# A change to a kernel

A Trainium2 kernel in raw Bass. Each change is traced through the code before it is run; then its result is given, and at the end why.

## The inputs

From the reference program:

~~~python
kernel_name = 'mk_dlrm_tower_d1_rec_r8_0ae9fb'
~~~

The reference program's inputs, by name, type and shape:

~~~text
dense_ctx: float32 [1024, 16]
ids: int32 [1024, 39]
tbl_0: float32 [12500, 16]
tbl_1: float32 [12500, 16]
tbl_2: float32 [1000, 16]
tbl_3: float32 [1000, 16]
tbl_4: float32 [12500, 16]
tbl_5: float32 [1250, 16]
tbl_6: float32 [125000, 16]
tbl_7: float32 [1250, 16]
tbl_8: float32 [1250, 16]
tbl_9: float32 [12500, 16]
tbl_10: float32 [1250, 16]
tbl_11: float32 [125000, 16]
tbl_12: float32 [125000, 16]
tbl_13: float32 [1000, 16]
tbl_14: float32 [12500, 16]
tbl_15: float32 [1250, 16]
tbl_16: float32 [1000, 16]
tbl_17: float32 [12500, 16]
tbl_18: float32 [1000, 16]
tbl_19: float32 [1250, 16]
tbl_20: float32 [12500, 16]
tbl_21: float32 [125000, 16]
tbl_22: float32 [1000, 16]
tbl_23: float32 [1000, 16]
tbl_24: float32 [125000, 16]
tbl_25: float32 [1250, 16]
tbl_26: float32 [125000, 16]
tbl_27: float32 [125000, 16]
tbl_28: float32 [1000, 16]
tbl_29: float32 [12500, 16]
tbl_30: float32 [12500, 16]
tbl_31: float32 [12500, 16]
tbl_32: float32 [1000, 16]
tbl_33: float32 [125000, 16]
tbl_34: float32 [12500, 16]
tbl_35: float32 [1000, 16]
tbl_36: float32 [12500, 16]
tbl_37: float32 [12500, 16]
tbl_38: float32 [12500, 16]
W_top1: float32 [400, 512]
b_top1: float32 [512]
W_top2: float32 [512, 256]
b_top2: float32 [256]
W_top3: float32 [256, 1]
L0_rec_W0: float32 [128, 1521]
L0_rec_b0: float32 [128]
L0_rec_W1: float32 [128, 4992]
L0_rec_b1: float32 [128]
L0_rec_W2: float32 [128, 4992]
L0_rec_b2: float32 [128]
~~~

## The kernel

This version passes the check below. Parts that the changes do not touch are left out, as marked.

~~~python
# ... lines 1 to 6 stand in the diff
def build_tower(nc, dense_ctx, ids, tables, W_top1, b_top1, W_top2, b_top2, W_top3, W0, b0, W1, b1, W2, b2, out):
    f32, f32r, i32 = mybir.dt.float32, mybir.dt.float32r, mybir.dt.int32
    ALU = mybir.AluOpType
    ACT = mybir.ActivationFunctionType
    AX = mybir.AxisListType
    BATCH = ids.shape[0]
    CHUNKS = BATCH // P
# ... lines 14 to 26 stand in the diff
    TILES = 2 * PAIR_TILES
    TILE = [(half, t) for half in range(2) for t in range(PAIR_TILES)]
    SLOT_BEFORE = [16 * sum(SHIFTS_OF[TILE[k][1]] for k in range(i % 2, i, 2)) for i in range(TILES + 2)]
    RING = 4
    SAMPLES_PER_G = P // D
    G_GROUPS = P // SAMPLES_PER_G
# ... lines 33 to 40 left out
    TERMS = [ACT_BEFORE[d][GROUPS] + 2 for d in range(D)]
# ... lines 42 to 44 left out
    def scaled(c, d, g):
        if d < 0:
            c, d = c - 1, d + D
        return (sum(len(a) for a in ACT_GROUPS) * c + sum(len(a) for a in ACT_GROUPS[:d])
                + sum(h <= g for h in ACT_GROUPS[d]))
    def summed(c, d, fields):
# ... lines 51 to 59 stand in the diff
    G_BEFORE_X0T = sum(at < X0T_AT[0] for at in G_AT)
    Z2_PLACES = ([(8, g) for g in (2, 3, 3, 4, 5, 5, 7, 9)]
# ... lines 62 to 64 left out
    H1_AT, H1_LATER = ((15, 2), (15, 5), (15, 8), (0, 1)), 3
    H1_OUT_AT = (1, 1)
# ... lines 67 to 104 stand in the diff
    with ctx:
        def sb(name, shape, dt=f32):
            return ctx.enter_context(nc.sbuf_tensor(name, shape, dt))
        def sem(name):
            return ctx.enter_context(nc.semaphore(name))
# ... lines 110 to 112 left out
        v_hi = sb("v_hi", [PER_TILE * FIELDS, PAIR_TILES, H], f32r)
        v_lo = sb("v_lo", [PER_TILE * FIELDS, PAIR_TILES, H], f32r)
# ... lines 115 to 119 left out
        b0_col = sb("b0_col", [P, 1])
# ... lines 121 to 124 left out
        ident = sb("ident", [P, P])
        own = sb("own", [P, SAMPLES_PER_G])
        ids_sb = sb("ids_sb", [P, CHUNKS, FIELDS], i32)
        idx = sb("idx", [P, FIELDS], i32)
        e_in = sb("e_in", [P, FIELDS, D])
        e_both = sb("e_both", [P, WRAPPED + FIELDS, D])
        e_mid = e_both[:, 0:WRAPPED, :]
        e_cur = e_both[:, WRAPPED:WRAPPED + FIELDS, :].rearrange("p f d -> p (f d)").rearrange(
            "p (d f) -> p d f", f=FIELDS)
        x0_t = sb("x0_t", [WRAPPED, COLS])
        x0_rep = sb("x0_rep", [PER_TILE * FIELDS, HALF])
        pairs = sb("pairs", [PER_TILE * FIELDS, 2, HALF])
        pairs_hi = sb("pairs_hi", [PER_TILE * FIELDS, 2, HALF], f32r)
        pairs_lo = sb("pairs_lo", [PER_TILE * FIELDS, 2, HALF], f32r)
        x1_hi = sb("x1_hi", [P, COLS], f32r)
        x1_lo = sb("x1_lo", [P, COLS], f32r)
        terms = sb("terms", [P, 2, H // 2, max(TERMS), 2])
        x2_s = sb("x2_s", [P, X2_SLOTS, H])
        x2_r = sb("x2_r", [P, G_GROUPS, H])
# ... lines 144 to 153 left out
        h1_sb = g_t[:, 4:4 + M1 // P, :]
# ... lines 155 to 176 stand in the diff
        x2_dram = nc.dram_tensor("x2_scratch", [D, P, H], f32, kind="Internal").ap()
        w0_in, w2_in, ids_in, dense_in, small_in, top_in = (
            sem(n) for n in ("w0_in", "w2_in", "ids_in", "dense_in", "small_in", "top_in"))
        w1_in = [sem(f"w1_in{i}") for i in range(-(-GROUPS // W1_PIECE))]
        consts_made, zeroed, own_made, e_cleared = (
            sem("consts_made"), sem("zeroed"), sem("own_made"), sem("e_cleared"))
        dense_cleared = sem("dense_cleared")
        bias_ps = sem("bias_ps")
        bias_sums, v_made = sem("bias_sums"), sem("v_made")
        setup_ps, setup_hi, setup_lo = sem("setup_ps"), sem("setup_hi"), sem("setup_lo")
        w2_ps, w2_ready = sem("w2_ps"), sem("w2_ready")
        idx_ready, gathered, e_mid_ready, e_cur_ready = (
# ... lines 189 to 195 stand in the diff
        y_group, act_group, dve_unit = sem("y_group"), sem("act_group"), sem("dve_unit")
        x2_done = sem("x2_done")
        x2_out = [sem(f"x2_out{i}") for i in range(2)]
        x2_in = sem("x2_in")
        dense_ps, dense_ready = sem("dense_ps"), sem("dense_ready")
# ... lines 201 to 219 left out
        def term(d, t):
            return terms[:, d % 2, :, t, :]
# ... lines 222 to 229 stand in the diff
                for c in range(2, CHUNKS - 2):
                    step(c, c % 2, layer1=True, following=True, previous=True, mlp=True, gathers=True)
            else:
                with eng.Fori(2, CHUNKS - 3, 2) as c:
                    step(c, 0, layer1=True, following=True, previous=True, mlp=True, gathers=True)
                    step(c + 1, 1, layer1=True, following=True, previous=True, mlp=True, gathers=True)
            step(CHUNKS - 2, 0, layer1=True, following=True, previous=True, mlp=True, gathers=False)
            step(CHUNKS - 1, 1, layer1=True, following=False, previous=True, mlp=True, gathers=False)
# ... lines 238 to 243 stand in the diff
        def w1_batch(q):
# ... lines 245 to 250 left out
        def _(sp):
# ... lines 252 to 268 left out
            def step(c, odd, layer1, following, previous, mlp, gathers):
# ... lines 270 to 289 stand in the diff
                    after(sp, x2_done, D * chunk + n * (q + 1))
                    after(sp, x2_in, 16 * chunk)
                    x = n * q % X2_SLOTS
                    sp.dma_start(x2_dram[n * q:n * (q + 1), :, :].rearrange("d b h -> b d h"),
                                 x2_s[:, x:x + n, :]).then_inc(x2_out[q % 2], 16)
# ... lines 295 to 313 left out
                if previous:
                    after(sp, dense_ps, c - 1)
                    sp.dma_start(dense_raw[:, :], dense_ctx[bass.ds((c - 1) * P, P), :]).then_inc(dense_in, 16)
                if layer1:
                    for i in range(PAIR_TILES + 1, TILES):
                        pair_tile(c, i)
                        if previous and i == X2_LAST_AFTER:
# ... lines 321 to 339 stand in the diff
                if layer1 and not following:
# ... lines 341 to 356 left out
            def tail():
                sp.wait_ge(y_ready, CHUNKS - 1)
                with nc.allow_non_contiguous_dma(reason="a thousand words off the partitions"):
# ... lines 360 to 390 stand in the diff
                    n = TILES * chunk + i
                    rows = ROWS_OF[t]
# ... lines 393 to 399 stand in the diff
                def lower_pairs(chunk, i):
                    n = TILES * chunk + i
                    rows = ROWS_OF[TILE[i][1]]
# ... lines 403 to 409 left out
                def make_block(g):
# ... lines 411 to 416 left out
                    nc.gpsimd.tensor_tensor(
                        blocks[:, g % BLOCK_SLOTS, 0:FIELDS, :],
                        xb[:, g, :].unsqueeze(2).to_broadcast(shape),
                        own[:, :].unsqueeze(1).to_broadcast(shape), ALU.mult).then_inc(block_made, 1)
                for d in range(D):
# ... lines 422 to 435 stand in the diff
                                make_block(r)
                    if layer1 and d == Z0_ADD_SLICE:
                        pool.wait_ge(z0_summed, 2 * (c + 1))
                        nc.gpsimd.tensor_tensor(z0[:, odd, :], z0_part[:, :], z0[:, odd, :],
                                                ALU.add).then_inc(z0_ready, 1)
                    if made:
# ... lines 442 to 448 stand in the diff
                batch = w1_batch(q)
                n = piece_width(q)
                act.wait_ge(setup_ps, batch + 1)
# ... lines 452 to 455 left out
            for q in range(SETUP_V):
                batch = v_batch(q)
                act.wait_ge(setup_ps, batch + 1)
                for i, t in enumerate(range(4 * q, min(4 * q + 4, PAIR_TILES))):
                    rows = ROWS_OF[t]
                    last = nc.scalar.activation(v_hi[0:rows, t, :], ring[0:rows, batch % RING, i * H:(i + 1) * H],
                                                ACT.Copy)
# ... lines 463 to 480 stand in the diff
                def copy_x0():
                    after(act, dve_unit, summed(c, 0, 0))
# ... lines 483 to 498 stand in the diff
                    nc.scalar.activation(
                        g_t[:, :, g * SAMPLES_PER_G:(g + 1) * SAMPLES_PER_G],
                        side[:, g % 2, 0:SAMPLES_PER_G * GCOLS].rearrange("p (j b) -> p j b", j=GCOLS),
# ... lines 502 to 511 stand in the diff
                    if following and layer1 and not previous and (d, g) in W2_OUT_AT:
# ... lines 513 to 515 left out
                        nc.scalar.activation(w2_t[:, BANK * q:BANK * q + n], side[:, q % 2, 0:n],
# ... lines 517 to 524 stand in the diff
                                             bias=b2_sum[:, 0:1]).then_inc(z2_ready, 1)
# ... lines 526 to 543 left out
                    if mlp and (d, g) == Y_OUT_AT:
                        after(act, y_ps, c - 1)
# ... lines 546 to 563 stand in the diff
                        act.wait_ge(e_mid_ready, c + 1)
# ... lines 565 to 580 left out
            def tail():
# ... lines 582 to 610 left out
                nc.scalar.activation(h2_sb[:, 0, :].rearrange("p (b g) -> p b g", g=G_GROUPS),
                                     by_group(l0_ps[:, 0:P]), ACT.Relu, bias=btop2[:, 0:1]).then_inc(h2_even, 1)
                act.wait_ge(y_ps, CHUNKS)
                nc.scalar.activation(y_row, side[0:1, 1, 0:P], ACT.Copy).then_inc(y_ready, 1)
# ... lines 615 to 621 stand in the diff
            nc.vector.memset(dense_t[:, :], 0.0).then_inc(dense_cleared, 1)
            nc.vector.memset(wtop1[:, 3, :], 0.0).then_inc(dense_cleared, 1)
            dve.wait_ge(consts_made, 1)
            nc.vector.tensor_reduce(own[:, :], ident[:, :].rearrange("p (d b) -> p b d", d=D), AX.X,
                                    ALU.add).then_inc(own_made, 1)
            dve.wait_ge(own_made, 1)
            for i in range(BLOCK_SLOTS):
# ... lines 629 to 635 stand in the diff
                    step40 = FIELDS + 1
                    n = i1 - i0
# ... lines 638 to 644 stand in the diff
            def w1_lower(q):
# ... lines 646 to 666 left out
            nc.vector.tensor_scalar(b0_sum[:, :], b0_col[:, :], float(D), None, ALU.mult).then_inc(bias_sums, 1)
            nc.vector.tensor_scalar(b2_sum[:, :], b2_col[:, :], float(D), None, ALU.mult).then_inc(bias_sums, 1)
# ... lines 669 to 681 stand in the diff
                    else:
                        after(dve, h1_ps, c - 1)
                    dst = z0_part[:, :] if half == 0 else z0[:, odd, :]
# ... lines 685 to 710 stand in the diff
                        after(dve, act_group, scaled(c, e, GROUPS - 1))
# ... lines 712 to 721 left out
                    if part == SUM_PARTS - 1:
# ... lines 723 to 735 stand in the diff
                        dve.wait_ge(e_mid_ready, c + 1)
# ... lines 737 to 771 left out
            def tail():
# ... lines 773 to 782 left out
                for m in range(1, M1 // P, 2):
                    dve.wait_ge(h1_part, m + 1)
                    nc.vector.tensor_scalar(h1_sb[:, m, :], ring[:, m, 0:P], btop1[:, m:m + 1], 0.0,
                                            ALU.add, ALU.max).then_inc(h1_odd, 1)
                dve.wait_ge(h2_ps, CHUNKS)
# ... lines 788 to 794 stand in the diff
            def bank_free(batch):
# ... lines 796 to 821 left out
            for m in range(M1 // P):
# ... lines 823 to 846 stand in the diff
                            continue
                        if j == 0:
                            after(pe, g_ready, G_GROUPS * c)
                            pe.wait_ge(w2_ready, GROUPS)
# ... lines 851 to 883 left out
                    if mlp and (d, g) == Y_AT:
                        after(pe, h2_ready, c - 1)
                        for k in range(M2 // P):
# ... lines 887 to 894 stand in the diff
                            after(pe, g_ready, G_GROUPS * (c - 1) + min(G_BEFORE_X0T - 1 + q, G_GROUPS))
# ... lines 896 to 920 left out
                    if following and layer1 and not previous and (d, g) in W2_AT:
# ... lines 922 to 926 left out
                        for i, j in enumerate(range(GROUP * q, min(GROUP * (q + 1), FIELDS))):
                            last = nc.tensor.transpose(side[:, q % 2, i * H:(i + 1) * H],
# ... lines 929 to 936 stand in the diff
                        after(pe, x1_hi_ready, k)
# ... lines 938 to 958 left out
            def tail():
# ... lines 960 to 1020 left out
                for k in range(M2 // P):
# ... lines 1022 to 1028 stand in the diff
def kernel(**inputs):
    import numpy as _np
# ... lines 1031 to 1045 left out
~~~

## The check

Each version is built for the chip and then run in the instruction-level simulator with its race detector on. The run must end, and the outputs must be finite and agree with the reference within bounds. A version can fail by a data race, a semaphore race, a deadlock, NaN or inf, wrong values, a read of memory that it has not written, or a refusal by the build. The simulator fills memory that was never written with NaN and refuses most reads of bytes that still belong to an earlier tile.

## Change 1, to the kernel above

~~~diff
--- before.py
+++ after.py
@@ -1,6 +1,7 @@
 import concourse.bass as bass
 from concourse import mybir
 from contextlib import ExitStack
+from collections import namedtuple
 FIELDS, D, H = 39, 16, 128
 P = 128
 TABLES = FIELDS
@@ -14,13 +15,14 @@
     COLS = D * P
     HALF = COLS // 2
     SHIFTS = FIELDS // 2 + 1
-    WRAPPED = FIELDS + SHIFTS - 1
+    WRAPPED = FIELDS + SHIFTS
     TURNED = max(WRAPPED, P // 2 + 1)
     PER_TILE = P // FIELDS
     PAIR_TILES = -(-SHIFTS // PER_TILE)
-    SHIFTS_OF = [min(PER_TILE, SHIFTS - PER_TILE * t) for t in range(PAIR_TILES)]
-    ROWS_OF = [n * FIELDS for n in SHIFTS_OF]
-    FIRST_SLOTS = 4
+    SHIFTS_OF = [PER_TILE] * PAIR_TILES
+    TILE_ROWS = PER_TILE * FIELDS
+    ROWS_OF = [TILE_ROWS] * PAIR_TILES
+    COPY_ROWS = FIELDS + PER_TILE * (PAIR_TILES - 1)
     BANK = 512
     GROUP = BANK // H
     GROUPS = -(-FIELDS // GROUP)
@@ -51,9 +53,8 @@
         if d < 0:
             c, d = c - 1, d + D
         return sum(v[GROUPS] for v in DVE_BEFORE) * c + sum(v[GROUPS] for v in DVE_BEFORE[:d]) + fields
-    COPY_AT, CUR_FROM, MOVE_AT = (1, 5), 3, (4, 2)
-    X0T_AT, X0T_OUT_AT, X0T_BANK = ((5, 0), (5, 2), (8, 9), (9, 9)), ((5, 3), (5, 5), (9, 3), (10, 3)), (1, 0, 1, 1)
-    FIRST_REP_AT = (5, 6)
+    COPY_AT, CUR_FROM = (1, 5), 3
+    X0T_AT, X0T_BANK = ((5, 0), (5, 2), (8, 9), (9, 9)), (1, 0, 1, 1)
     G_AT = ((2, 7), (3, 1), (3, 4), (3, 7), (4, 1), (4, 4), (4, 7), (5, 5), (5, 7), (5, 9), (6, 1), (6, 4), (6, 7),
             (7, 1), (7, 4), (7, 7))
     G_OUT_AT = [(d, g + 3) if g < 7 else (d + 1, g - 7) for d, g in G_AT]
@@ -67,38 +68,47 @@
     H2_AT, H2_OUT_AT = ((1, 7), (1, 9)), (2, 2)
     Y_AT, Y_OUT_AT = (2, 5), (2, 8)
     assert len(Z2_PLACES) == FIELDS
-    FIRST_MADE = 7
+    Plan = namedtuple("Plan", "move_at x0t_at x0t_out_at first_made x1_hi_at x1_lo_at gathers index_slice")
+    EVERY_STEP = Plan(move_at=(4, 2), x0t_at=X0T_AT, x0t_out_at=((5, 3), (5, 5), (9, 3), (10, 3)), first_made=7,
+                      x1_hi_at={1: (6, 7), 0: (14, 7)}, x1_lo_at={1: (6, 9), 0: (15, 1)},
+                      gathers=(3, 3, 2, 2, 0, 2, 4, 2, 3, 2, 3, 2, 3, 2, 4, 2), index_slice=5)
+    FIRST_STEP = Plan(move_at=(5, 2), x0t_at=((6, 0), (6, 2), (9, 9), (10, 9)),
+                      x0t_out_at=((6, 3), (6, 5), (10, 3), (11, 3)), first_made=8,
+                      x1_hi_at={1: (6, 7), 0: (15, 4)}, x1_lo_at={1: (6, 9), 0: (15, 6)},
+                      gathers=(3, 3, 2, 2, 2, 2, 4, 4, 3, 3, 2, 3, 3, 2, 3, 2), index_slice=6)
+    def plan(c):
+        return FIRST_STEP if isinstance(c, int) and c == 0 else EVERY_STEP
+    def late(c):
+        return sum(plan(c).gathers[:plan(c).index_slice])
+    assert sum(EVERY_STEP.gathers) == FIELDS and FIELDS - late(1) == sum(FIRST_STEP.gathers) - late(0)
     def tile_made(c, d, layer1, following):
         if d < PAIR_TILES - 1:
             return (c, PAIR_TILES + 1 + d) if layer1 else None
         if d == D - 1:
             return (c + 1, PAIR_TILES) if following else None
-        if not FIRST_MADE <= d < FIRST_MADE + PAIR_TILES:
+        begin = plan(c).first_made
+        if not begin <= d < begin + PAIR_TILES:
             return None
-        return (c + 1, d - FIRST_MADE) if following else None
+        return (c + 1, d - begin) if following else None
     def tile_multiplied(c, d, layer1, following):
         if d < PAIR_TILES:
             return (c, PAIR_TILES + d) if layer1 else None
-        if not FIRST_MADE < d <= FIRST_MADE + PAIR_TILES:
+        begin = plan(c).first_made
+        if not begin < d <= begin + PAIR_TILES:
             return None
-        return (c + 1, d - FIRST_MADE - 1) if following else None
+        return (c + 1, d - begin - 1) if following else None
     L0_AT = [{0: (8, 9), 8: (6, 8)}.get(d, (3, 5)) for d in range(D)]
-    X1_HI_AT = {1: (6, 7), 0: (14, 7)}
-    X1_LO_AT = {1: (6, 9), 0: (15, 1)}
+    def l0_at(c, d):
+        return (1, 2) if plan(c) is FIRST_STEP and d == D - 1 else L0_AT[d]
     Z0_AT = {0: (0, 4), 1: (8, 1)}
     Z0_ADD_SLICE = 9
     HI_AT = 7
-    MADE_MID, LO_MID = 1, 7
     BLOCK_SLOTS = 4
-    GATHERS = (3, 3, 2, 2, 0, 2, 4, 2, 3, 2, 3, 2, 3, 2, 4, 2)
-    INDEX_SLICE = 5
-    LATE = sum(GATHERS[:INDEX_SLICE])
-    assert sum(GATHERS) == FIELDS
     X2_WRITES = {13: 0, 2: 1, 6: 2}
     X2_LAST_AFTER, X0_AFTER = 9, 11
     X2_SLOTS = 8
     W1_PIECE, W1_FIRST = 2, 2
-    W2_AT = ((10, 6), (11, 1), (11, 6), (12, 1), (12, 6), (13, 1), (13, 6), (14, 1), (14, 6), (15, 1))
+    W2_AT = ((11, 5), (12, 0), (12, 3), (12, 6), (13, 0), (13, 3), (13, 6), (14, 0), (14, 3), (14, 6))
     W2_OUT_AT = [(d, g + 3) for d, g in W2_AT]
     QUARTERS = 4
     ctx = ExitStack()
@@ -155,22 +165,31 @@
         y_row = g_t[0:1, 1, :]
         w12_raw = g_t[:, :, :].rearrange("p j b -> p (j b)")[:, 0:FIELDS * H]
         w0_raw = x2_r[:, :, :].rearrange("p g h -> p (g h)")[:, 0:FIELDS * FIELDS]
-        more_pairs = x2_r[:, :, :].rearrange("p (s g) h -> p s (g h)", s=2)[0:PER_TILE * FIELDS, :, :]
-        v_raw = x2_s[:, :, :].rearrange("p d h -> p (d h)")[:, 0:SHIFTS * FIELDS]
+        v_raw = x2_s[:, :, :].rearrange("p d h -> p (d h)")[:, 0:PAIR_TILES * TILE_ROWS]
         ring = ctx.enter_context(nc.psum_tensor("ring", [P, RING, BANK], f32))
         l0_ps = ctx.enter_context(nc.psum_tensor("l0_ps", [P, HALF], f32))
         side = ctx.enter_context(nc.psum_tensor("side", [P, 2, BANK], f32))
         def pair_slot(chunk, i):
-            if isinstance(chunk, int) and chunk == 0 and i < PAIR_TILES:
-                s = i % FIRST_SLOTS
-                count = sum(16 * SHIFTS_OF[k] for k in range(s, i + 1, FIRST_SLOTS))
-                return pairs[:, s, :] if s < 2 else more_pairs[:, s - 2, :], pair_in[s], count
             s = i % 2
             return (pairs[:, s, :], pair_in[s],
                     loads(chunk, s) + SLOT_BEFORE[i] + 16 * SHIFTS_OF[TILE[i][1]])
         def loads(chunk, s):
-            elsewhere = sum(16 * SHIFTS_OF[i] for i in range(PAIR_TILES) if i % 2 == s and i % FIRST_SLOTS >= 2)
-            return SLOT_BEFORE[TILES + s] * chunk - elsewhere
+            turned = sum(16 * SHIFTS_OF[TILE[i][1]] for i in range(PAIR_TILES + 1) if i % 2 == s)
+            return SLOT_BEFORE[TILES + s] * chunk - turned
+        triples = terms[:, :, :, :, :].rearrange("p x a t b -> p (x a t b)")
+        HALF_D = D // 2
+        x = 0
+        spread = []
+        for n in (TILE_ROWS, COPY_ROWS * PER_TILE, TILE_ROWS, TILE_ROWS):
+            spread.append(triples[:, x:x + n * HALF_D].rearrange("p (r d) -> p r d", d=HALF_D))
+            x += n * HALF_D
+        rep_rows, tile_rows = (spread[0], spread[2]), (spread[1], spread[3])
+        def in_threes(first, count, step, half):
+            one = e_both[:, first:first + count, HALF_D * half:HALF_D * (half + 1)]
+            return bass.AP(tensor=one.tensor, offset=one.offset,
+                           ap=[one.ap[0], [D, count], [step * D, PER_TILE], [1, HALF_D]])
+        def threes(rows):
+            return rows.rearrange("p (f n) d -> p f n d", n=PER_TILE)
         y_dram = out.rearrange("(c p) o -> p (c o)", p=P)
         y_last = out[(CHUNKS - 1) * P:CHUNKS * P, :].rearrange("b o -> o b")
         x0_dram = nc.dram_tensor("x0_scratch", [D, P, FIELDS], f32, kind="Internal").ap()
@@ -189,7 +208,9 @@
             sem("idx_ready"), sem("gathered"), sem("e_mid_ready"), sem("e_cur_ready"))
         x0t_ps, x0t_ready, x0_out, xb_in = sem("x0t_ps"), sem("x0t_ready"), sem("x0_out"), sem("xb_in")
         rep_in = sem("rep_in")
-        pair_in = [sem(f"pair_in{s}") for s in range(FIRST_SLOTS)]
+        pair_in = [sem(f"pair_in{s}") for s in range(2)]
+        first_ps, rep_made = sem("first_ps"), sem("rep_made")
+        rep_spread, tiles_spread = sem("rep_spread"), sem("tiles_spread")
         pair_made, pair_hi, pair_lo, pair_used = sem("pair_made"), sem("pair_hi"), sem("pair_lo"), sem("pair_used")
         x1_hi_ready, x1_lo_ready, z0_summed, z0_ready = (
             sem("x1_hi_ready"), sem("x1_lo_ready"), sem("z0_summed"), sem("z0_ready"))
@@ -222,8 +243,8 @@
         def after(eng, semaphore, count):
             if not isinstance(count, int) or count > 0:
                 eng.wait_ge(semaphore, count)
-        def steps(eng, step, tail, unrolled=False):
-            step(-1, 1, layer1=False, following=True, previous=False, mlp=False, gathers=True)
+        def steps(eng, first, step, tail, unrolled=False):
+            first()
             step(0, 0, layer1=True, following=True, previous=False, mlp=False, gathers=True)
             step(1, 1, layer1=True, following=True, previous=True, mlp=False, gathers=True)
             if unrolled:
@@ -238,6 +259,16 @@
             tail()
         def halves(c, layer1, following):
             return [(1, c)] * layer1 + [(0, c + 1)] * following
+        FIRST_TILES = PAIR_TILES + 1
+        REP_PS = [2, PAIR_TILES + 3]
+        def tile_ps(k):
+            return k + 3 if k < PAIR_TILES else k + 4
+        def first_banks(k):
+            x = 2 * ((k + 1) % 2) if k < PAIR_TILES else 2
+            return x
+        def first_product(k):
+            x = first_banks(k)
+            return ring[0:TILE_ROWS, x:x + 2, :].rearrange("p a b -> p (a b)")
         SETUP_W1 = GROUPS
         SETUP_V = -(-PAIR_TILES // 4)
         SETUP = SETUP_V + SETUP_W1
@@ -270,20 +301,16 @@
                 def pair_tile(chunk, i):
                     half, t = TILE[i]
                     products, loaded, _ = pair_slot(chunk, i)
-                    if isinstance(chunk, int) and chunk == 0 and i < PAIR_TILES:
-                        after(sp, pair_lo, i - FIRST_SLOTS + 1)
-                        after(sp, v_made, 1)
-                    else:
-                        after(sp, pair_lo, TILES * chunk + i - 1)
+                    after(sp, pair_lo, TILES * chunk + i - 1)
                     for n in range(SHIFTS_OF[t]):
                         s = PER_TILE * t + n
-                        sp.dma_start(products[n * FIELDS:(n + 1) * FIELDS, :],
+                        sp.dma_start(products[n:TILE_ROWS:PER_TILE, :],
                                      x0_t[s:s + FIELDS, half * HALF:(half + 1) * HALF]).then_inc(loaded, 16)
                 def rep(chunk, half):
                     after(sp, x0t_ready, 4 * chunk + 2 * half + 2)
                     after(sp, pair_made, PAIR_TILES * (2 * chunk + half))
                     for n in range(PER_TILE):
-                        sp.dma_start(x0_rep[n * FIELDS:(n + 1) * FIELDS, :],
+                        sp.dma_start(x0_rep[n:TILE_ROWS:PER_TILE, :],
                                      x0_t[0:FIELDS, half * HALF:(half + 1) * HALF]).then_inc(rep_in, 16)
                 def x2_write(chunk, q):
                     n = D // QUARTERS
@@ -321,19 +348,13 @@
                             x2_back()
                         if i == X0_AFTER:
                             x0_write()
-                            if not previous:
-                                after(sp, setup_ps, SETUP)
-                                sp.dma_start(w12_raw, W2).then_inc(w2_in, 16)
                         if following and i in X2_WRITES:
                             x2_write(c, X2_WRITES[i])
                 if following:
-                    if layer1:
-                        rep(c + 1, 0)
-                    else:
-                        after(sp, x0t_ready, 2)
+                    rep(c + 1, 0)
                     for i in range(PAIR_TILES):
                         pair_tile(c + 1, i)
-                        if layer1 and i in X2_WRITES:
+                        if i in X2_WRITES:
                             x2_write(c, X2_WRITES[i])
                     rep(c + 1, 1)
                     pair_tile(c + 1, PAIR_TILES)
@@ -360,31 +381,36 @@
                     sp.dma_start(y_dram[:, 0:CHUNKS - 1], y_sb[:, 0:CHUNKS - 1]).then_inc(y_out, 16)
                 sp.wait_ge(y_ready, CHUNKS)
                 sp.dma_start(y_last, y_row).then_inc(y_out, 16)
-            steps(sp, step, tail, unrolled=True)
+            def first():
+                sp.wait_ge(setup_ps, SETUP)
+                sp.dma_start(w12_raw, W2).then_inc(w2_in, 16)
+                sp.wait_ge(x0t_ready, 4)
+            steps(sp, first, step, tail, unrolled=True)
             sp.wait_ge(y_out, 32)
             for i in range(2):
                 sp.wait_ge(x2_out[i], 32 * CHUNKS)
             sp.wait_ge(x0_out, 16 * CHUNKS)
         @block.gpsimd
         def _(pool):
-            def gather(chunk, f):
+            def gather(dst, indices, f):
                 nc.gpsimd.indirect_dma_start(
-                    e_in[:, f, :], None, tables[f], bass.IndirectOffsetOnAxis(ap=idx[:, f:f + 1], axis=0)
+                    dst[:, f, :], None, tables[f], bass.IndirectOffsetOnAxis(ap=indices[:, f:f + 1], axis=0)
                 ).then_inc(gathered, 16)
             nc.gpsimd.memset(ident[:, :], 0.0).then_inc(zeroed, 1)
             pool.wait_ge(zeroed, 1)
             nc.gpsimd.affine_select(out=ident[:, :], in_=ident[:, :], compare_op=ALU.not_equal, fill=1.0, base=0,
                                     pattern=[[-1, P]], channel_multiplier=1).then_inc(consts_made, 1)
             pool.wait_ge(ids_in, 16)
-            nc.gpsimd.tensor_copy(idx[:, :], ids_sb[:, 0, :]).then_inc(idx_ready, 1)
-            pool.wait_ge(idx_ready, 1)
             for f in range(FIELDS):
-                gather(0, f)
+                gather(e_mid, ids_sb[:, 0, :], f)
+            def first():
+                for f in range(FIELDS - late(0)):
+                    gather(e_in, ids_sb[:, 1, :], f)
             def step(c, odd, layer1, following, previous, mlp, gathers):
                 def next_index():
                     pool.wait_ge(gathered, 16 * FIELDS * (c + 2))
                     nc.gpsimd.tensor_copy(idx[:, :], ids_sb[:, c + 2, :]).then_inc(idx_ready, 1)
-                    pool.wait_ge(idx_ready, c + 3)
+                    pool.wait_ge(idx_ready, c + 1)
                     pool.wait_ge(e_mid_ready, c + 2)
                 def multiply_pairs(chunk, i):
                     half, t = TILE[i]
@@ -393,7 +419,10 @@
                     products, loaded, count = pair_slot(chunk, i)
                     if isinstance(chunk, int) and chunk == 0 and i == PAIR_TILES + 1:
                         pool.wait_ge(pair_made, n)
-                    after(pool, rep_in, 16 * PER_TILE * (2 * chunk + half + 1))
+                    if isinstance(chunk, int) and chunk == 0:
+                        pool.wait_ge(rep_made, 4)
+                    else:
+                        after(pool, rep_in, 16 * PER_TILE * (2 * chunk + half - 1))
                     after(pool, loaded, count)
                     nc.gpsimd.tensor_tensor(products[0:rows, :], x0_rep[0:rows, :], products[0:rows, :],
                                             ALU.mult).then_inc(pair_made, 1)
@@ -422,14 +451,17 @@
                     made = tile_made(c, d, layer1, following) if layer1 else None
                     if made:
                         multiply_pairs(*made)
-                    if layer1 and following and d < INDEX_SLICE:
-                        for f in range(FIELDS - LATE + sum(GATHERS[:d]), FIELDS - LATE + sum(GATHERS[:d + 1])):
-                            gather(c + 1, f)
-                    if gathers and d == INDEX_SLICE - 1:
+                    begin, counts = plan(c).index_slice, plan(c).gathers
+                    if following and d < begin:
+                        done = FIELDS - late(c) + sum(counts[:d])
+                        for f in range(done, done + counts[d]):
+                            gather(e_in, ids_sb[:, 1, :] if plan(c) is FIRST_STEP else idx, f)
+                    if gathers and d == begin - 1:
                         next_index()
-                    if gathers and d >= INDEX_SLICE:
-                        for f in range(sum(GATHERS[INDEX_SLICE:d]), sum(GATHERS[INDEX_SLICE:d + 1])):
-                            gather(c + 2, f)
+                    if gathers and d >= begin:
+                        done = sum(counts[begin:d])
+                        for f in range(done, done + counts[d]):
+                            gather(e_in, idx, f)
                     if previous:
                         for r in range(G_GROUPS):
                             if G_AT[r][0] == d + 1:
@@ -442,7 +474,7 @@
                         lower_pairs(*made)
             def tail():
                 pass
-            steps(pool, step, tail)
+            steps(pool, first, step, tail)
         @block.scalar
         def _(act):
             def w1_upper(q):
@@ -463,18 +495,24 @@
                 last.then_inc(setup_hi, 1)
             for q in range(W1_FIRST, GROUPS):
                 w1_upper(q)
+            def x1_half(chunk, half):
+                after(act, pair_used, PAIR_TILES * (2 * chunk + half + 1))
+                after(act, y_group, GROUPS * (D * (chunk - 1) + D // 2 * (half + 1)))
+                nc.scalar.activation(x1_hi[:, half * HALF:(half + 1) * HALF], l0_ps[:, :], ACT.Identity,
+                                     bias=b0_col[:, 0:1]).then_inc(x1_hi_ready, 1)
+            def pair_upper(chunk, i):
+                n = TILES * chunk + i
+                rows = ROWS_OF[TILE[i][1]]
+                after(act, pair_made, n + 1)
+                after(act, pair_used, n - 1)
+                nc.scalar.activation(pairs_hi[0:rows, i % 2, :], pair_slot(chunk, i)[0][0:rows, :],
+                                     ACT.Copy).then_inc(pair_hi, 1)
             def step(c, odd, layer1, following, previous, mlp, gathers):
-                def x1_half(chunk, half):
-                    after(act, pair_used, PAIR_TILES * (2 * chunk + half + 1))
-                    after(act, y_group, GROUPS * (D * (chunk - 1) + D // 2 * (half + 1)))
-                    nc.scalar.activation(x1_hi[:, half * HALF:(half + 1) * HALF], l0_ps[:, :], ACT.Identity,
-                                         bias=b0_col[:, 0:1]).then_inc(x1_hi_ready, 1)
                 def move_x0():
                     after(act, gathered, 16 * FIELDS * (c + 2))
                     after(act, x0t_ps, 4 * (c + 1))
                     after(act, e_cur_ready, c + 1)
-                    if layer1:
-                        act.wait_ge(dve_unit, summed(c, CUR_FROM, 0))
+                    act.wait_ge(dve_unit, summed(c, CUR_FROM, 0))
                     nc.scalar.activation(e_mid[:, 0:FIELDS, :], e_in[:, :, :], ACT.Copy)
                     nc.scalar.activation(e_mid[:, FIELDS:WRAPPED, :], e_in[:, 0:WRAPPED - FIELDS, :],
                                          ACT.Copy).then_inc(e_mid_ready, 1)
@@ -483,16 +521,6 @@
                     after(act, x0_out, 16 * c)
                     nc.scalar.activation(e_cur, e_mid[:, 0:FIELDS, :].rearrange("p f d -> p d f"),
                                          ACT.Copy).then_inc(e_cur_ready, 1)
-                def pair_upper(d):
-                    made = tile_made(c, d, layer1, following)
-                    if made:
-                        chunk, i = made
-                        n = TILES * chunk + i
-                        rows = ROWS_OF[TILE[i][1]]
-                        after(act, pair_made, n + 1)
-                        after(act, pair_used, n - 1)
-                        nc.scalar.activation(pairs_hi[0:rows, i % 2, :], pair_slot(chunk, i)[0][0:rows, :],
-                                             ACT.Copy).then_inc(pair_hi, 1)
                 def evacuate_g(chunk, g):
                     after(act, g_ps, G_GROUPS * chunk + g + 1)
                     after(act, y_ps, chunk)
@@ -502,10 +530,9 @@
                         ACT.Copy).then_inc(g_ready, 1)
                 def evacuate_x0t(q):
                     after(act, x0t_ps, 4 * (c + 1) + q + 1)
-                    if layer1:
-                        for s in range(2):
-                            after(act, pair_in[s], loads(c + 1, s))
-                    after(act, rep_in, 16 * PER_TILE * 2 * (c + 1))
+                    for s in range(2):
+                        after(act, pair_in[s], loads(c + 1, s))
+                    after(act, rep_in, 16 * PER_TILE * 2 * c)
                     nc.scalar.activation(x0_t[:, q * BANK:(q + 1) * BANK], side[0:WRAPPED, X0T_BANK[q], :],
                                          ACT.Copy).then_inc(x0t_ready, 1)
                 def side_work(d, g):
@@ -517,8 +544,8 @@
                                              ACT.Copy).then_inc(w2_ready, 1)
                     if previous and (d, g) in G_OUT_AT:
                         evacuate_g(c - 1, G_OUT_AT.index((d, g)))
-                    if following and (d, g) in X0T_OUT_AT:
-                        evacuate_x0t(X0T_OUT_AT.index((d, g)))
+                    if following and (d, g) in plan(c).x0t_out_at:
+                        evacuate_x0t(plan(c).x0t_out_at.index((d, g)))
                     if previous and (d, g) == Z2_OUT_AT:
                         after(act, z2_ps, c)
                         nc.scalar.activation(z2_sb, side[:, 0, 0:P], ACT.Identity,
@@ -546,18 +573,14 @@
                         nc.scalar.activation(y_sb[:, bass.ds(c - 2, 1)], side[:, 1, 0:1], ACT.Copy).then_inc(y_ready, 1)
                     if layer1 and (d, g) == COPY_AT:
                         copy_x0()
-                    if following and (d, g) == MOVE_AT:
+                    if following and (d, g) == plan(c).move_at:
                         move_x0()
-                    if following and not layer1 and (d, g) == FIRST_REP_AT:
-                        act.wait_ge(x0t_ready, 2)
-                        for n in range(PER_TILE):
-                            act.dma_start(x0_rep[n * FIELDS:(n + 1) * FIELDS, :],
-                                          x0_t[0:FIELDS, 0:HALF]).then_inc(rep_in, 16)
                     for half, chunk in halves(c, layer1, following):
-                        if (d, g) == X1_HI_AT[half]:
+                        if (d, g) == plan(c).x1_hi_at[half]:
                             x1_half(chunk, half)
-                    if g == HI_AT:
-                        pair_upper(d)
+                    made = tile_made(c, d, layer1, following)
+                    if made and g == HI_AT:
+                        pair_upper(*made)
                 for d in range(D):
                     n = D * c + d
                     if layer1 and d == 0:
@@ -615,7 +638,36 @@
             act.wait_ge(small_in, 48)
             act.wait_ge(bias_sums, 3)
             act.wait_ge(top_in, 96)
-            steps(act, step, tail)
+            def first():
+                act.wait_ge(gathered, 16 * FIELDS)
+                act.wait_ge(e_cleared, 1)
+                nc.scalar.activation(e_mid[:, FIELDS:WRAPPED, :], e_mid[:, 0:WRAPPED - FIELDS, :],
+                                     ACT.Copy).then_inc(e_mid_ready, 1)
+                act.wait_ge(e_mid_ready, 1)
+                nc.scalar.activation(threes(tile_rows[0][:, 0:TILE_ROWS, :]), in_threes(0, FIELDS, 1, 0),
+                                     ACT.Copy).then_inc(tiles_spread, 1)
+                act.wait_ge(first_ps, 1)
+                nc.scalar.activation(x0_rep[:, 0:BANK], ring[0:PER_TILE * FIELDS, 0, :], ACT.Copy).then_inc(rep_made, 1)
+                for k in range(PAIR_TILES):
+                    pair_upper(0, k)
+                    if k == 3:
+                        nc.scalar.activation(threes(rep_rows[1]), in_threes(0, FIELDS, 0, 1),
+                                             ACT.Copy).then_inc(rep_spread, 1)
+                    if k == 4:
+                        nc.scalar.activation(threes(tile_rows[1]), in_threes(0, FIELDS, 1, 1),
+                                             ACT.Copy).then_inc(tiles_spread, 1)
+                    if k in (1, 2):
+                        q = k + 1
+                        act.wait_ge(x0t_ps, q + 1)
+                        nc.scalar.activation(x0_t[:, q * BANK:(q + 1) * BANK], side[0:WRAPPED, q % 2, :],
+                                             ACT.Copy).then_inc(x0t_ready, 3 if q == 2 else 1)
+                act.wait_ge(first_ps, REP_PS[1])
+                for x in range(2):
+                    nc.scalar.activation(x0_rep[:, x * BANK:(x + 1) * BANK], ring[0:PER_TILE * FIELDS, x, :],
+                                         ACT.Copy).then_inc(rep_made, 1)
+                x1_half(0, 0)
+                pair_upper(0, PAIR_TILES)
+            steps(act, first, step, tail)
         @block.vector
         def _(dve):
             nc.vector.memset(e_both[:, WRAPPED:WRAPPED + FIELDS, :], 0.0).then_inc(e_cleared, 1)
@@ -629,7 +681,12 @@
                 last = nc.vector.tensor_copy(blocks[:, i, FIELDS, :], own[:, :])
             last.then_inc(own_made, 2)
             dve.wait_ge(w0_in, 16)
-            nc.vector.tensor_copy(v_raw[:, 0:FIELDS], w0_raw[:, 0:FIELDS * FIELDS:FIELDS + 1])
+            def v_columns(shift, i0, i1):
+                x = TILE_ROWS * (shift // PER_TILE) + shift % PER_TILE
+                return v_raw[:, x + PER_TILE * i0:x + PER_TILE * (i1 - 1) + 1:PER_TILE]
+            for s in range(SHIFTS, PER_TILE * PAIR_TILES):
+                nc.vector.memset(v_columns(s, 0, FIELDS), 0.0)
+            nc.vector.tensor_copy(v_columns(0, 0, FIELDS), w0_raw[:, 0:FIELDS * FIELDS:FIELDS + 1])
             for s in range(1, SHIFTS):
                 for i0, i1, a, b in ((0, FIELDS - s, s, FIELDS * s),
                                      (FIELDS - s, FIELDS, s - FIELDS, FIELDS * (s - FIELDS))):
@@ -638,7 +695,7 @@
                     x = step40 * i0 + a
                     y = step40 * i0 + b
                     last = nc.vector.tensor_tensor(
-                        v_raw[:, s * FIELDS + i0:s * FIELDS + i1],
+                        v_columns(s, i0, i1),
                         w0_raw[:, x:x + step40 * (n - 1) + 1:step40],
                         w0_raw[:, y:y + step40 * (n - 1) + 1:step40], ALU.add)
             last.then_inc(v_made, 1)
@@ -669,13 +726,13 @@
             dve.wait_ge(top_in, 96)
             dve.wait_ge(bias_ps, 1)
             nc.vector.tensor_tensor(btop1[:, :], side[:, 1, 0:M1 // P], btop1[:, :], ALU.add).then_inc(bias_sums, 1)
+            def x1_lower(chunk, half):
+                x = slice(half * HALF, (half + 1) * HALF)
+                after(dve, x1_hi_ready, 2 * chunk + half + 1)
+                nc.vector.scalar_tensor_tensor(out=x1_lo[:, x], in0=l0_ps[:, :], scalar=b0_col[:, 0:1],
+                                               in1=x1_hi[:, x].bitcast(f32), op0=ALU.add,
+                                               op1=ALU.subtract).then_inc(x1_lo_ready, 1)
             def step(c, odd, layer1, following, previous, mlp, gathers):
-                def x1_lower(chunk, half):
-                    x = slice(half * HALF, (half + 1) * HALF)
-                    after(dve, x1_hi_ready, 2 * chunk + half + 1)
-                    nc.vector.scalar_tensor_tensor(out=x1_lo[:, x], in0=l0_ps[:, :], scalar=b0_col[:, 0:1],
-                                                   in1=x1_hi[:, x].bitcast(f32), op0=ALU.add,
-                                                   op1=ALU.subtract).then_inc(x1_lo_ready, 1)
                 def z0_half(half):
                     if half == 0:
                         after(dve, z0_ready, c)
@@ -685,26 +742,6 @@
                     nc.vector.tensor_reduce(
                         by_group(dst), l0_ps[:, :].rearrange("p (d b g) -> p b g d", b=SAMPLES_PER_G, g=G_GROUPS),
                         AX.X, ALU.add).then_inc(z0_summed, 1)
-                def first_pairs(d, g):
-                    made = tile_made(c, d, layer1, following)
-                    made_at, lo_at = (8, 9) if d == D - 1 else (MADE_MID, LO_MID)
-                    if made and g in (made_at, lo_at):
-                        chunk, i = made
-                        n = TILES * chunk + i
-                        half, t = TILE[i]
-                        rows = ROWS_OF[t]
-                        products, loaded, count = pair_slot(chunk, i)
-                        if g == made_at:
-                            after(dve, rep_in, 16 * PER_TILE * (2 * chunk + half + 1))
-                            after(dve, loaded, count)
-                            nc.vector.tensor_tensor(products[0:rows, :], x0_rep[0:rows, :], products[0:rows, :],
-                                                    ALU.mult).then_inc(pair_made, 1)
-                        else:
-                            after(dve, pair_hi, n + 1)
-                            after(dve, pair_used, n - 1)
-                            nc.vector.tensor_tensor(pairs_lo[0:rows, i % 2, :], products[0:rows, :],
-                                                    pairs_hi[0:rows, i % 2, :].bitcast(f32),
-                                                    ALU.subtract).then_inc(pair_lo, 1)
                 def sum_terms(e, part):
                     d = e % D
                     if part == 0:
@@ -723,13 +760,11 @@
                         last.then_inc(x2_done, 1)
                 def side_work(d, g):
                     for half, chunk in halves(c, layer1, following):
-                        if (d, g) == X1_LO_AT[half]:
+                        if (d, g) == plan(c).x1_lo_at[half]:
                             x1_lower(chunk, half)
                     for half in range(2):
                         if layer1 and (d, g) == Z0_AT[half]:
                             z0_half(half)
-                    if not layer1:
-                        first_pairs(d, g)
                 for d in range(D):
                     n = D * c + d
                     if layer1 and d == 0:
@@ -788,7 +823,38 @@
                 nc.vector.tensor_scalar(h2_sb[:, 1, :].rearrange("p (b g) -> p b g", g=G_GROUPS),
                                         by_group(l0_ps[:, BANK:BANK + P]), btop2[:, 1:2], 0.0,
                                         ALU.add, ALU.max).then_inc(h2_odd, 1)
-            steps(dve, step, tail)
+            def first():
+                dve.wait_ge(gathered, 16 * FIELDS)
+                nc.vector.tensor_copy(threes(rep_rows[0]), in_threes(0, FIELDS, 0, 0)).then_inc(rep_spread, 1)
+                dve.wait_ge(e_mid_ready, 1)
+                nc.vector.tensor_copy(threes(tile_rows[0][:, TILE_ROWS:, :]),
+                                      in_threes(FIELDS, COPY_ROWS - FIELDS, 1, 0)).then_inc(tiles_spread, 1)
+                dve.wait_ge(first_ps, REP_PS[0])
+                nc.vector.tensor_copy(x0_rep[:, BANK:HALF], ring[0:PER_TILE * FIELDS, 1, :]).then_inc(rep_made, 1)
+                def product(k):
+                    rows = ROWS_OF[TILE[k][1]]
+                    dve.wait_ge(rep_made, 2 if k < PAIR_TILES else 4)
+                    dve.wait_ge(first_ps, tile_ps(k))
+                    nc.vector.tensor_tensor(pairs[0:rows, k % 2, :], x0_rep[0:rows, :], first_product(k),
+                                            ALU.mult).then_inc(pair_made, 1)
+                def lower(k):
+                    rows = ROWS_OF[TILE[k][1]]
+                    dve.wait_ge(pair_hi, k + 1)
+                    after(dve, pair_used, k - 1)
+                    nc.vector.tensor_tensor(pairs_lo[0:rows, k % 2, :], pairs[0:rows, k % 2, :],
+                                            pairs_hi[0:rows, k % 2, :].bitcast(f32),
+                                            ALU.subtract).then_inc(pair_lo, 1)
+                product(0)
+                product(1)
+                for k in range(PAIR_TILES - 2):
+                    lower(k)
+                    product(k + 2)
+                lower(PAIR_TILES - 2)
+                lower(PAIR_TILES - 1)
+                product(PAIR_TILES)
+                x1_lower(0, 0)
+                lower(PAIR_TILES)
+            steps(dve, first, step, tail)
         @block.tensor
         def _(pe):
             pe.wait_ge(consts_made, 1)
@@ -823,24 +889,24 @@
                 last = nc.tensor.matmul(side[:, 1, m:m + 1], wtop1[:, 0, m * P:(m + 1) * P], b0_sum[:, :],
                                         start=True, stop=True)
             last.then_inc(bias_ps, 1)
+            def layer0(chunk, i, x):
+                half, t = TILE[i]
+                rows = ROWS_OF[t]
+                n = 2 * chunk + half
+                if x == 0:
+                    if t == 0:
+                        after(pe, x1_hi_ready, n)
+                        after(pe, x1_lo_ready, n)
+                        after(pe, z0_summed, n)
+                    after(pe, pair_lo, TILES * chunk + i + 1)
+                p_hi, p_lo = pairs_hi[0:rows, i % 2, x:x + BANK], pairs_lo[0:rows, i % 2, x:x + BANK]
+                acc = l0_ps[:, x:x + BANK]
+                nc.tensor.matmul(acc, v_hi[0:rows, t, :], p_hi, start=(t == 0), stop=False)
+                nc.tensor.matmul(acc, v_lo[0:rows, t, :], p_hi, start=False, stop=False)
+                last = nc.tensor.matmul(acc, v_hi[0:rows, t, :], p_lo, start=False, stop=(t == PAIR_TILES - 1))
+                if x:
+                    last.then_inc(pair_used, 1)
             def step(c, odd, layer1, following, previous, mlp, gathers):
-                def layer0(chunk, i, x):
-                    half, t = TILE[i]
-                    rows = ROWS_OF[t]
-                    n = 2 * chunk + half
-                    if x == 0:
-                        if t == 0:
-                            after(pe, x1_hi_ready, n)
-                            after(pe, x1_lo_ready, n)
-                            after(pe, z0_summed, n)
-                        after(pe, pair_lo, TILES * chunk + i + 1)
-                    p_hi, p_lo = pairs_hi[0:rows, i % 2, x:x + BANK], pairs_lo[0:rows, i % 2, x:x + BANK]
-                    acc = l0_ps[:, x:x + BANK]
-                    nc.tensor.matmul(acc, v_hi[0:rows, t, :], p_hi, start=(t == 0), stop=False)
-                    nc.tensor.matmul(acc, v_lo[0:rows, t, :], p_hi, start=False, stop=False)
-                    last = nc.tensor.matmul(acc, v_hi[0:rows, t, :], p_lo, start=False, stop=(t == PAIR_TILES - 1))
-                    if x:
-                        last.then_inc(pair_used, 1)
                 def side_work(d, g):
                     for j in range(FIELDS):
                         if not previous or Z2_PLACES[j] != (d, g):
@@ -887,8 +953,8 @@
                             last = nc.tensor.matmul(side[:, 1, 0:1], h2_sb[:, k, :], wtop3[:, k:k + 1],
                                                     start=(k == 0), stop=(k == M2 // P - 1))
                         last.then_inc(y_ps, 1)
-                    if following and (d, g) in X0T_AT:
-                        q = X0T_AT.index((d, g))
+                    if following and (d, g) in plan(c).x0t_at:
+                        q = plan(c).x0t_at.index((d, g))
                         if q == 0:
                             after(pe, e_mid_ready, c + 2)
                         if previous:
@@ -929,8 +995,8 @@
                                                        w12_raw[:, j * H:(j + 1) * H], ident[:, :])
                         last.then_inc(w2_ps, 1)
                     used = tile_multiplied(c, d, layer1, following)
-                    if used and g in L0_AT[d]:
-                        layer0(*used, L0_AT[d].index(g) * BANK)
+                    if used and g in l0_at(c, d):
+                        layer0(*used, l0_at(c, d).index(g) * BANK)
                 for d in range(D):
                     if layer1 and d % (D // 2) == 0:
                         k = 2 * c + d // (D // 2) + 1
@@ -1022,7 +1088,52 @@
                     last = nc.tensor.matmul(side[0:1, 1, 0:P], wtop3[:, k:k + 1], h2_sb[:, k, :],
                                             start=(k == 0), stop=(k == M2 // P - 1))
                 last.then_inc(y_ps, 1)
-            steps(pe, step, tail)
+            def first():
+                def turned(bank, rows, d0):
+                    for i in range(4):
+                        last = nc.tensor.transpose(ring[0:TILE_ROWS, bank, i * P:(i + 1) * P], rows[:, :, d0 + i],
+                                                   ident[:, :])
+                    return last
+                def tile(k):
+                    half, t = TILE[k]
+                    x = first_banks(k)
+                    if k == 1:
+                        pe.wait_ge(rep_made, 2)
+                    elif k:
+                        pe.wait_ge(pair_made, k - 1 if k < PAIR_TILES else PAIR_TILES)
+                    pe.wait_ge(tiles_spread, 2 if k < PAIR_TILES else 3)
+                    r = PER_TILE * PER_TILE * t
+                    for y in range(2):
+                        last = turned(x + y, tile_rows[half][:, r:r + TILE_ROWS, :], 4 * y)
+                    last.then_inc(first_ps, 1)
+                pe.wait_ge(rep_spread, 1)
+                for y in range(2):
+                    turned(y, rep_rows[0], 4 * y).then_inc(first_ps, 1)
+                tile(0)
+                tile(1)
+                pe.wait_ge(e_mid_ready, 1)
+                for q in range(2, 4):
+                    for i in range(4):
+                        last = nc.tensor.transpose(side[0:TURNED, q % 2, i * P:(i + 1) * P],
+                                                   e_both[:, 0:TURNED, 4 * q + i], ident[:, :])
+                    last.then_inc(x0t_ps, 3 if q == 2 else 1)
+                tile(2)
+                for k in range(PAIR_TILES):
+                    for x in range(0, HALF, BANK):
+                        layer0(0, k, x)
+                    if k + 3 < PAIR_TILES:
+                        tile(k + 3)
+                    elif k + 3 == PAIR_TILES:
+                        pe.wait_ge(pair_made, PAIR_TILES - 1)
+                        pe.wait_ge(rep_spread, 2)
+                        for y in range(2):
+                            last = turned(y, rep_rows[1], 4 * y)
+                        last.then_inc(first_ps, 1)
+                    elif k + 3 == PAIR_TILES + 1:
+                        tile(PAIR_TILES)
+                pe.wait_ge(rep_made, 4)
+                pe.wait_ge(pair_made, FIRST_TILES)
+            steps(pe, first, step, tail)
 _TABLES = [f"tbl_{f}" for f in range(TABLES)]
 _INS = (["dense_ctx", "ids"] + _TABLES + ["W_top1", "b_top1", "W_top2", "b_top2", "W_top3"]
         + [f"L0_rec_{kind}{layer}" for layer in range(3) for kind in "Wb"])
~~~

### Trace

1. Hunks, in order.
- Constants: `WRAPPED` 58 to 59, `SHIFTS_OF = [3]*7`, `TILE_ROWS` 117, `COPY_ROWS` 57; `FIRST_SLOTS` goes.
- `Plan` gives step 0 its own places, `first_made=8` and gather counts.
- `pair_slot`/`loads` drop `more_pairs`; `terms` is viewed as `triples`, cut into four spreads.
- New semaphores `first_ps`, `rep_made`, `rep_spread`, `tiles_spread`; `pair_in` shrinks to two.
- `steps` calls `first()` in place of `step(-1, ...)`.
- SP: products and `x0_rep` rows are interleaved by three; its `first` loads W2.
- Pool: chunk 0 is gathered into `e_mid`, and `first` gathers part of chunk 1 into `e_in`.
- ACT: `first` wraps `e_mid`, spreads rows, evacuates PSUM, and makes upper parts.
- DVE: `v_columns` interleaves `v_raw`; `first` makes products and lower parts.
- PE: `layer0` is hoisted; `first` transposes into `ring` and `side`.

2. Indices. The row order is 3f+n in `x0_rep`, the products and `v_raw`. Tile t takes spread rows 9t to 9t+117; t=6 takes 54 to 171, and 171 = 57*3. Row 9t+3f+n holds field f+3t+n, which is the product row for shift 3t+n. The highest field read is 56+2 = 58, inside `WRAPPED` = 59. The padding shift 20 gets zero weights from `v_columns(s, 0, FIELDS)`, and `x0_t[20:59]` exists. `v_raw` needs 819 of 1024 floats.

3. Does `triples` hold the spreads? They take (117+171+117+117)*8 = 4176 floats; `terms` has 256*max(TERMS), so 17 terms are needed. The lines defining `ACT_BEFORE` are left out, so this remains undecided and carries no verdict.

4. PSUM in `first`. Repeat rows go to banks 0,1 (`first_ps` 1, 2), tile 0 to 2,3 (3), tile 1 to 0,1 after `rep_made` 2 (4), and tile 2 to 2,3 after `pair_made` 1 (5). Tiles 3 to 6 give 6 to 9, the second repeat gives 10 (`REP_PS[1]` = 10) after `pair_made` 6, and tile 7 gives 11, as `tile_ps(7)` = 7+4. Each bank pair is refilled only after its product or copy has been counted. ACT rewrites `x0_rep` after `pair_upper(0, 6)`, which waited for `pair_made` 7, so no product still reads the old half.

5. Can `first` deadlock? DVE `product(3)` needs `first_ps` 6, tile 3, which follows `layer0(0, 0, ...)`, needing only `pair_lo` 1. `lower(k)` needs `pair_hi` k+1, and ACT makes these in order. ACT waits for `x0t_ps` 3 and 4 after uppers 1 and 2; PE issued both transposes before tile 2. `product(7)` needs `first_ps` 11, which needs `pair_made` 7 and `tiles_spread` 3; ACT gives the latter after upper 4. `x1_half(0, 0)` needs `pair_used` 7, independent of tile 7. The chain advances.

6. DMA counts. `turned` is 4*48 = 192 per slot, so `pair_slot(0, 8)` waits for -192+192+48 = 48, its first three loads. `loads(1, s)` = 336-192 = 144, three tiles. Chunk 1 half 0 waits for `rep_in` 48*(2-1) = 48. These agree. In step 0, d = 8 to 14 makes tiles 0 to 6 of chunk 1 and d = 9 to 15 multiplies them; `l0_at` puts the last at (15,2), before the upper x1 at (15,4).

7. Gather counts. Step 0 has late(0) = 3+3+2+2+2+2 = 14, so `first` issues 39-14 = 25 gathers of chunk 1. The remaining 29 in step 0 equal 39-10 for step 1. The totals close, but the semaphore needs its own look.

8. Which increments can meet the first wait on `gathered`? Pool runs `for f in range(FIELDS): gather(e_mid, ids_sb[:, 0, :], f)`, 39 gathers of 16, or 624. Then `steps` immediately calls `first()`, whose body is only `gather(e_in, ids_sb[:, 1, :], f)` 25 times. All 64 use `.then_inc(gathered, 16)`, up to 1024. No printed pool line waits between the two loops.

ACT's `first` begins with `act.wait_ge(gathered, 16 * FIELDS)`, and so does DVE's `first`: both want 624. Suppose 38 chunk 0 gathers have landed, 608, and one is still writing `e_mid`. A chunk 1 gather's 16 raises the count to 624, and both waits pass.

9. Does the queue's order close that? The Trainium skill's DMA page says that DMAs through the same engine may start in order but are not guaranteed to finish their writes in order. It also warns that two in-flight DMAs sharing one semaphore can let a wait pass before the earlier has fully landed, since partial increments from the later one fill the count. Issuing both loops from the pool therefore does not close it.

The removed path held the gate: chunk 1 gathers began in `step(-1)` only after `next_index()`, with `pool.wait_ge(gathered, 16 * FIELDS * (c + 2))` = 624. Switching the source from `idx` to `ids_sb[:, 1, :]` removed the need for `next_index` there, and its wait went as well. In step 0, `next_index` waits for 1248 after exactly 78 gathers, so later totals are sound.

10. What would follow the early pass? ACT copies `e_mid[:, 0:WRAPPED - FIELDS, :]` and DVE reads `in_threes(0, FIELDS, 0, 0)`, both possibly before a field is written. The ambiguity is in the wait itself on every schedule; the stale read needs an unlucky completion order.

11. Remaining places. The transposes of `e_both[:, 0:65, ...]` read six rows of the `e_cur` region, which `e_cleared` covers. `rep_spread` 2 and `tiles_spread` 3 rise only after the chain has passed the first of their lower waits. `x0_t` columns 0 to 1023 are unwritten for chunk 0, but chunk 0 reads only half 1 by DMA.

12. Weighing. The new dataflow closes on indices, banks and progress. The fault is the shared `gathered` count: two waits for 624 can be satisfied by any mixture of 64 gathers in flight. The race detector is expected to report a semaphore race at those waits, before any resulting read of unwritten `e_mid` matters. The unseen `terms` size is the main remaining uncertainty.

Verdict before the run: it fails with a semaphore race (chance of passing: 7 in 100).

### Result

The version failed with a semaphore race.

~~~text
SemaphoreRace: Activation (I-2357) waits for semaphore $125 gathered >= 624, which can be met by Pool (I-765) (incremented it to 16), Pool (I-768) (incremented it to 32), Pool (I-771) (incremented it to 48), Pool (I-774) (incremented it to 64), Pool (I-777) (incremented it to 80), Pool (I-780) (incremented it to 96), Pool (I-783) (incremented it to 112), Pool (I-786) (incremented it to 128), Pool (I-789) (incremented it to 144), Pool (I-792) (incremented it to 160), Pool (I-795) (incremented it to 176), Pool (I-798) (incremented it to 192), Pool (I-801) (incremented it to 208), Pool (I-804) (incremented it to 224), Pool (I-807) (incremented it to 240), Pool (I-810) (incremented it to 256), Pool (I-813) (incremented it to 272), Pool (I-816) (incremented it to 288), Pool (I-819) (incremented it to 304), Pool (I-822) (incremented it to 320), Pool (I-825) (incremented it to 336), Pool (I-828
~~~

## Trying a fix

Step 8 found this fault: the message, cut at I-828, names the Activation wait for `gathered >= 624`. `pool.wait_ge(gathered, 16 * FIELDS)` before the 25 `e_in` gathers orders their increments behind all 39 counted ones, covering DVE's wait too and leaving later totals unchanged.

~~~diff
--- before.py
+++ after.py
@@ -405,4 +405,5 @@
                 gather(e_mid, ids_sb[:, 0, :], f)
             def first():
+                pool.wait_ge(gathered, 16 * FIELDS)
                 for f in range(FIELDS - late(0)):
                     gather(e_in, ids_sb[:, 1, :], f)
~~~

At the new wait only the chunk 0 gathers have been issued, so 624 means all 39 landed, and every chunk 1 increment follows them. The pool depends on nothing but its own DMAs there, so no deadlock arises, and the 1248 wait of `next_index` keeps its total. The risk is a second fault behind the first: the unprinted size of `terms`, left-out setup code that must match the interleaved `v_raw`, or a missed ordering in `first`. Chance of passing: 84 in 100.

The patched version failed with a data race.

~~~text
RaceCondition: Single-core race (core 0)
WRITE(pairs) without proper synchronization with prior op READ(pairs) which is DVE instruction #74, but this WRITE is only synchronized with DVE instructions through #72.
Prior Instruction I-6865 : DVE TensorTensor wait:S[pair_hi]>=1 out=[dt.float32r@pairs_lo_set:[[2048, 117], [1, 1024]]] in=[dt.float32@pairs_set:[[2048, 117], [1, 1024]], dt.float32@pairs_hi_set:[[2048, 117], [1, 1024]]] op=AluOpType.subtract  update:S[pair_lo]++1
Current Instruction I-6868 : DVE TensorTensor wait:S[first_ps]>=5 out=[dt.float32@pairs_set:[[2048, 117], [1, 1024]]] in=[dt.float32@x0_rep_set:[[1024, 117], [1, 1024]], dt.float32@ring_set+1024:[[2048, 117], [1, 1024]]] op=AluOpType.mult  update:S[pair_made]++1
~~~

### A second try, on top of the first

The first fault is gone and one that it hid now shows. On DVE, I-6865 is `lower(0)`: it waits for `pair_hi` >= 1, reads `pairs` slot 0 and raises `pair_lo`. I-6868 is `product(2)`: it waits for `first_ps` >= 5 and writes the same slot. Queue order on one engine does not prove the read finished, and neither `rep_made` 2 nor `first_ps` 5 depends on `lower(0)`; DVE is covered only through #72. Change 1 brought this in with the loop of `lower(k)` then `product(k + 2)`, which has no wait between the two. `product(k)` reuses the slot of `lower(k - 2)`, which raises `pair_lo` to k-1. A wait for that count inside `product` mends every such pair, `product(7)` after `lower(5)` included; 0 and 1 need none.

~~~diff
--- before.py
+++ after.py
@@ -837,4 +837,5 @@
                     dve.wait_ge(rep_made, 2 if k < PAIR_TILES else 4)
                     dve.wait_ge(first_ps, tile_ps(k))
+                    after(dve, pair_lo, k - 1)
                     nc.vector.tensor_tensor(pairs[0:rows, k % 2, :], x0_rep[0:rows, :], first_product(k),
                                             ALU.mult).then_inc(pair_made, 1)
~~~

Each `product(k)` from 2 on now follows the last DVE read of its slot, and the ACT read is already covered because `lower` waited for `pair_hi`. The count k-1 comes from lower parts earlier in DVE's own order, and later increments follow the wait, so neither a deadlock nor a semaphore race should result. The printed hand-overs of `pairs_hi`, `x0_rep` and the ring banks check out; left-out code, `terms` and the values remain the risk. Chance of passing: 76 in 100.

The patched version passed the check.

The run confirms that the two waits together satisfy the check; the Pool wait alone failed, the DVE wait alone was not run, and the patched version was not run on a chip. Both reported faults are gone, though no run shows that a chip would meet the second. The Pool wait orders more than the data needs, since the two batches write different tiles: it gives up overlap between the two chunks' gathers. "`product(7)` after `lower(5)` included" is false: `first_ps` 11 already follows `pair_lo` 6. "No wait between the two" overlooks the waits that open `product`. "Later increments follow the wait" is false for `product(7)`: `lower(6)` stands before that wait, but its increment comes behind the six counted ones in DVE's own order.

## Why change 1 failed

A wait on a shared semaphore must be met only by the increments that it means to count, or the extra ones must be ordered behind those or behind the wait. The message reports a breach of this rule, though its printed part ends before any chunk 1 gather can be told from it, and the Trainium skill's DMA page supports the rule: two DMAs in flight on one semaphore can let a wait pass before the earlier one has landed. Before the change, `next_index()` in the removed `step(-1, ...)` kept the two batches apart.

The second run adds a rule for reused buffers: the detector takes an earlier DVE read as finished only through a wait or an explicit drain, even when DVE itself issues the later write. Before the change, a product was made in a reused slot only after SP had waited for `pair_lo` and loaded the slot; the new `first()` writes them straight from `ring` and lost that wait.

On a chip ACT and DVE could read stale `e_mid`; that was not run.

The trace in hindsight. The forecast was right. Step 8 decided it, with step 9 tracing the lost `next_index()` wait. Step 5's "ACT waits for `x0t_ps` 3 and 4 after uppers 1 and 2; PE issued both transposes before tile 2" holds. Its "independent of tile 7" is false: PE issues `tile(PAIR_TILES)` before `layer0(0, 6, ...)`, which raises `pair_used` to 7, so `x1_half(0, 0)` does stand behind tile 7. There is still no deadlock, because tile 7 waits only for `pair_made` 7 and `tiles_spread` 3, which need nothing from `x1_half(0, 0)`. Step 12's "The new dataflow closes on indices, banks and progress" left one reuse unexamined: `product(k)` overwrites `pairs[0:rows, k % 2, :]`, which `lower(k - 2)` read. For k = 2 to 6 only DVE's own order stood between them, and the second run reported the case k = 2; for k = 7 the wait for `first_ps` 11 follows `layer0(0, 5, ...)`, which waited for `pair_lo` 6. Step 3 rested on left-out lines; the pass of the patched version makes a `terms` overflow unlikely, since the patches leave it untouched.

To carry over. When a prologue replaces a step and starts the next chunk's DMAs early, check that a wait still orders the later batch's increments behind the counted ones or behind the wait that counts them, or give the batches separate semaphores; otherwise a total can be met by the later batch. Check as well that the write to each reused slot is still ordered behind its last reader by a wait or an explicit drain, directly or through other waits, the same engine's reads included.
